# A change to a kernel

A Trainium2 kernel in Tile. Each change is traced through the code before it is run; then its result is given, and at the end why.

## The inputs

The reference program's inputs, by name, type and shape:

~~~text
x: float32 [64, 64, 128]
ctx_1024: float32 [64, 64, 128]
mask_BxSx1_ff1: float32 [64, 64, 1]
mask_BxSx1024_bf0: bool [64, 64, 128]
mask_Bx1xSxS2_if1: int32 [64, 1, 64, 64]
mask_Bx1xSxS2_ik0: int32 [64, 1, 64, 64]
L0_xattn_content_bias: float32 [16, 64]
L0_xattn_position_bias: float32 [16, 64]
L0_xattn_Wq: float32 [128, 1024]
L0_xattn_Wk: float32 [128, 1024]
L0_xattn_Wv: float32 [128, 1024]
L0_xattn_Wr: float32 [128, 1024]
L0_xattn_Wo: float32 [1024, 128]
L0_xattn_ln1_g: float32 [128]
L0_xattn_ln1_b: float32 [128]
L0_xattn_W1: float32 [128, 512]
L0_xattn_b1: float32 [512]
L0_xattn_W2: float32 [512, 128]
L0_xattn_b2: float32 [128]
L0_xattn_ln2_g: float32 [128]
L0_xattn_ln2_b: float32 [128]
L1_xattn_msa_Wv: float32 [8, 8]
L1_xattn_msa_Wk: float32 [8, 8]
L1_xattn_msa_Wq: float32 [8, 8]
L1_xattn_msa_Wo: float32 [128, 128]
L1_xattn_msa_bo: float32 [128]
L1_xattn_ca_Wv: float32 [8, 8]
L1_xattn_ca_Wk: float32 [8, 8]
L1_xattn_ca_Wq: float32 [8, 8]
L1_xattn_ca_Wo: float32 [128, 128]
L1_xattn_ca_bo: float32 [128]
L1_xattn_ff_W1: float32 [512, 128]
L1_xattn_ff_b1: float32 [512]
L1_xattn_ff_W2: float32 [128, 512]
L1_xattn_ff_b2: float32 [128]
L1_xattn_ln1_g: float32 [128]
L1_xattn_ln1_b: float32 [128]
L1_xattn_ln2_g: float32 [128]
L1_xattn_ln2_b: float32 [128]
L1_xattn_ln3_g: float32 [128]
L1_xattn_ln3_b: float32 [128]
L2_xattn_Wt: float32 [128, 128]
L2_xattn_bt: float32 [128]
L2_xattn_Wv: float32 [128, 128]
L2_xattn_bv: float32 [128]
L2_xattn_Wg: float32 [128, 256]
L2_xattn_bg: float32 [128]
L2_xattn_gamma: float32 [128]
L2_xattn_beta: float32 [128]
L3_xattn_sa_ln_g: float32 [128]
L3_xattn_sa_ln_b: float32 [128]
L3_xattn_sa_in_w: float32 [384, 128]
L3_xattn_sa_in_b: float32 [384]
L3_xattn_sa_out_w: float32 [128, 128]
L3_xattn_sa_out_b: float32 [128]
L3_xattn_ca_q_ln_g: float32 [128]
L3_xattn_ca_q_ln_b: float32 [128]
L3_xattn_ca_kv_ln_g: float32 [128]
L3_xattn_ca_kv_ln_b: float32 [128]
L3_xattn_ca_in_w: float32 [384, 128]
L3_xattn_ca_in_b: float32 [384]
L3_xattn_ca_out_w: float32 [128, 128]
L3_xattn_ca_out_b: float32 [128]
L3_xattn_moe_ln_g: float32 [128]
L3_xattn_moe_ln_b: float32 [128]
L3_xattn_router_w: float32 [8, 128]
L3_xattn_router_b: float32 [8]
L3_xattn_e_fc1_w: float32 [8, 512, 128]
L3_xattn_e_fc1_b: float32 [8, 512]
L3_xattn_e_fc2_w: float32 [8, 128, 512]
L3_xattn_e_fc2_b: float32 [8, 128]
~~~

## The kernel

This version passes the check below. Parts that the changes do not touch are left out, as marked.

~~~python
from contextlib import ExitStack
import concourse.bass as bass
import concourse.tile as tile
from concourse import mybir
from concourse.masks import make_identity
from concourse._compat import with_exitstack
F32 = mybir.dt.float32
I32 = mybir.dt.int32
U8 = mybir.dt.uint8
AF = mybir.ActivationFunctionType
ALU = mybir.AluOpType
AX = mybir.AxisListType
P = 128
B = 64
S = 64
D = 128
NB = 8
T = NB * S
NBLK = T // P
NG = B // NB
NP = 8
NE = 8
NFC = 4
NEG = -1.0e30
EPS = 1e-5
_C = {}
_n = 0
for _name, _w in [
    ("cb", 8), ("pb", 8), ("l0_b1", 4), ("npm", 32), ("l1_b1", 4), ("bt", 1), ("bv", 1),
    ("sa_g", 1), ("sa_b", 1), ("cq_g", 1), ("cq_b", 1), ("ckv_g", 1), ("ckv_b", 1),
    ("moe_g", 1), ("moe_b", 1), ("sa_in_b", 3), ("ca_in_b", 3), ("fc1_b", 32),
]:
    _C[_name] = (_n, _n + _w)
    _n += _w
NCOL = _n
_ROWS = [
# ... lines 37 to 41 left out
_R = {name: i * P for i, name in enumerate(_ROWS)}
_RB = len(_ROWS) * P
NROW = _RB + NE
@with_exitstack
def kernel_body(ctx: ExitStack, tc: tile.TileContext, a: dict, out: bass.AP):
    nc = tc.nc
    const = ctx.enter_context(tc.tile_pool(name="const", bufs=1))
    dram = ctx.enter_context(tc.tile_pool(name="dram", bufs=5, space=bass.MemoryType.DRAM))
    pools = {}
    def ctile(shape, name, dtype=F32):
        return const.tile(shape, dtype, tag=name, name=name)
    def wtile(shape, tag, bufs, dtype=F32):
        return pools["work"].tile(shape, dtype, tag=tag, bufs=bufs, name=tag)
    def pmm(name="mm"):
        return pools["psm"].tile([P, 512], F32, tag="mm", name=name)
    class stage:
        def __init__(self, name, **psum):
            self.name, self.psum = name, psum
        def __enter__(self):
            self.stack = ExitStack()
            enter = self.stack.enter_context
            pools["work"] = enter(tc.tile_pool(name=f"{self.name}_work", bufs=2))
            for k, n in self.psum.items():
                pools[k] = enter(tc.tile_pool(name=f"{self.name}_{k}", bufs=n, space=bass.MemoryType.PSUM))
        def __exit__(self, *e):
            self.stack.close()
    def v3(ap, n):
        return ap.rearrange("p (a b) -> p a b", a=n)
    def last(ap, n):
        return ap.unsqueeze(2).to_broadcast([ap.shape[0], ap.shape[1], n])
    def mid(ap, n):
        return ap.unsqueeze(1).to_broadcast([ap.shape[0], n, ap.shape[1]])
    def drive(work):
        running, wait, at = [], 0, 0
        while at < len(work) or running:
            if at < len(work) and wait <= 0:
                start, wait = work[at]
                running.append(start())
                at += 1
            wait -= 1
            for gen in list(running):
                if next(gen, "end") == "end":
                    running.remove(gen)
    cols = ctile([P, NCOL], "cols")
    nc.sync.dma_start(cols, a["cols"])
    def col(name, i=0):
        at = _C[name][0] + i
        return cols[:, at : at + 1]
    rows = ctile([P, NROW], "rows")
    def row(name, n=P):
        at = _R[name] if name != "rb" else _RB
        return rows[:, at : at + n]
    ident = ctile([P, P], "ident")
    make_identity(nc, ident[:, :])
    nhalf = ctile([P, NBLK], "nhalf")
    nc.gpsimd.memset(nhalf, -0.5)
    xs = [ctile([P, T], f"x{g}") for g in range(NG)]
    def transpose4(src):
        pt = pmm("tr4")
        for k in range(NBLK):
            nc.tensor.transpose(pt[:, k * P : (k + 1) * P], src[:, k * P : (k + 1) * P], ident)
        return pt
    def turned(src, tag="T", bufs=5):
        pt = transpose4(src)
        t = wtile([P, T], tag, bufs)
        nc.scalar.copy(t, pt)
        return t
    def normalise(dst, src, npm=None):
        st = wtile([P, NBLK, 6], "st6", 4)
        mv = wtile([P, NBLK, 2], "mv", 4)
        rs = wtile([P, NBLK], "rs", 4)
        for k in range(NBLK):
            nc.vector.bn_stats(st[:, k, :], src[:, k * P : (k + 1) * P])
        for k in range(NBLK):
            nc.vector.bn_aggr(mv[:, k, :], st[:, k, :])
        nc.vector.tensor_scalar(
            rs, mv[:, :, 1:2].rearrange("p a b -> p (a b)"), EPS, None, ALU.add
        )
        nc.gpsimd.tensor_tensor(rs, rs, nhalf, ALU.pow)
        if npm is not None:
            nc.gpsimd.tensor_tensor(rs, rs, npm, ALU.mult)
        if npm is None:
            nm = wtile([P, NBLK], "nmr", 4)
            nc.vector.scalar_tensor_tensor(
                nm, mv[:, :, 0:1].rearrange("p a b -> p (a b)"), -1.0, rs, op0=ALU.mult, op1=ALU.mult
            )
        yield
        for k in range(NBLK):
            ks = slice(k * P, (k + 1) * P)
            if npm is None:
                nc.scalar.activation(
                    dst[:, ks], src[:, ks], AF.Identity, scale=rs[:, k : k + 1], bias=nm[:, k : k + 1]
                )
            else:
                nc.vector.tensor_scalar(
                    dst[:, ks], src[:, ks], mv[:, k, 0:1], rs[:, k : k + 1], ALU.subtract, ALU.mult
                )
    def affine(dst, src, g, b, npm=None):
        nc.gpsimd.tensor_tensor(v3(dst[:, :], NBLK), v3(src[:, :], NBLK), mid(row(g), NBLK), ALU.mult)
        if npm is None:
            nc.gpsimd.tensor_tensor(v3(dst[:, :], NBLK), v3(dst[:, :], NBLK), mid(row(b), NBLK), ALU.add)
        else:
            for k in range(NBLK):
                nc.vector.scalar_tensor_tensor(
                    dst[:, k * P : (k + 1) * P], row(b), npm[:, k : k + 1],
                    dst[:, k * P : (k + 1) * P], op0=ALU.mult, op1=ALU.add,
                )
    def add_row(t, r):
        r = row(r) if isinstance(r, str) else r
        nc.gpsimd.tensor_tensor(v3(t[:, :], NBLK), v3(t[:, :], NBLK), mid(r, NBLK), ALU.add)
    def project(srcT, w):
        ps = pmm("proj")
        nc.tensor.matmul(ps if srcT.ndim == 2 else v3(ps[:, :], NB), lhsT=w, rhs=srcT, start=True, stop=True)
        return ps
    def tokens_by(srcT, w, n=1):
        ps = pmm("tok")
        for k in range(NBLK):
            for c in range(n):
                nc.tensor.matmul(
                    ps[:, k * P : (k + 1) * P],
                    lhsT=srcT(c)[:, k * P : (k + 1) * P],
                    rhs=w(c),
                    start=(c == 0),
                    stop=(c == n - 1),
                )
        return ps
    def hidden(srcT, w1, b1, hs, cs):
        for c in cs:
            ps = project(srcT, w1[:, c * P : (c + 1) * P])
            h = wtile([P, T], "h1", 6)
            if c % 2:
                nc.scalar.activation(h, ps, AF.Relu, bias=col(b1, c))
            else:
                nc.vector.tensor_scalar(h, ps, col(b1, c), 0.0, ALU.add, ALU.max)
            hs.append(h)
    def first_layer():
        wq0 = wtile([P, 1024], "wq0", 1)
        wk0 = wtile([P, 1024], "wk0", 1)
        wv0 = wtile([P, 1024], "wv0", 1)
        wo0 = wtile([P, NP, D], "wo0", 1)
        rT = wtile([P, NP, P], "rT", 1)
        w1_0 = wtile([P, 512], "w1_0", 1)
        w2_0 = wtile([P, NFC, D], "w2_0", 1)
        wr0 = [wtile([P, 512], "h1", 6) for _ in range(2)]
        peT = wtile([P, P], "peT", 1)
        pb8 = wtile([P, NP], "pb8", 1)
        cb8 = wtile([P, NP], "cb8", 1)
        nc.sync.dma_start(wq0, a["wq0"])
        nc.scalar.dma_start(peT, a["peT"])
        for h in range(2):
            nc.scalar.dma_start(wr0[h], a["wr0"][:, h * 512 : (h + 1) * 512])
        pb, cb = (cols[:, _C[k][0] : _C[k][1]] for k in ("pb", "cb"))
        nc.vector.tensor_scalar(pb8, pb, 0.125, None, ALU.mult)
        nc.vector.tensor_scalar(cb8, cb, 0.125, None, ALU.mult)
        groups = {}
        def load(g):
            kv = wtile([P, NB, 2, S], "kv", 3)
            for j, name in ((1, "xT"), (0, "ctxT")):
                nc.sync.dma_start(
                    kv[:, :, j, :],
                    a[name][:, g * T : (g + 1) * T].rearrange("d (b i) -> d b i", i=S),
                )
            m8 = wtile([P, NBLK, P], "m8", 1, U8)
            maskb = wtile([P, NBLK, P], "mb0", 2)
            nc.sync.dma_start(
                m8, a["mask0"][g * NB : (g + 1) * NB].rearrange("(k b) q j -> (b q) k j", b=2)
            )
            nc.vector.tensor_scalar(maskb, m8, NEG, None, ALU.mult)
            groups[g] = {"kv": kv, "maskb": maskb}
# ... lines 211 to 223 left out
        def rel(p, q):
# ... lines 225 to 246 left out
            scr = dram.tile([8, P * (P + 1)], F32, tag="scr", name="scr")
# ... lines 248 to 260 left out
        def keys(p, kv):
            kT = wtile([P, NB, P], "kT0", 3)
            for hb in range(2):
                hs = slice(4 * hb, 4 * hb + 4)
                psk = pmm("psk")
                nc.tensor.matmul(
                    psk, lhsT=wk0[:, p * P : (p + 1) * P],
                    rhs=kv[:, hs, :, :].rearrange("p b c i -> p (b c i)"),
                    start=True, stop=True,
                )
                nc.scalar.copy(kT[:, hs, :], v3(psk[:, :], 4))
            return kT
# ... lines 273 to 305 left out
                nm = wtile([P, NBLK], "nm", 6)
# ... lines 307 to 318 left out
        def weights_turned(ss):
            pTs = []
            for r in range(2):
                pt = pmm("pt0")
                for k in range(NBLK):
                    nc.tensor.transpose(pt[:, k * P : (k + 1) * P], ss[r][:, k, :], ident)
                pT = wtile([P, T], "pT", 4)
                nc.vector.tensor_copy(pT, pt)
                pTs.append(pT)
            return pTs
        def products(pTs, v):
            av = pmm("av0")
            for b in range(NB):
                for r in range(2):
                    rp = slice(64 * r, 64 * r + 64)
                    nc.tensor.matmul(
                        av[rp, b * S : (b + 1) * S],
                        lhsT=v[:, b, rp],
                        rhs=pTs[r][:, b * S : (b + 1) * S],
                        start=True,
                        stop=True,
                    )
            cx = wtile([P, T], "cx", 2)
            nc.vector.tensor_copy(cx, av)
            return cx
# ... lines 344 to 364 left out
        held = {}
        ends = []
        REL, KEY, SOFT, VAL = 5, 3, 2, 1
        for t in range(-REL, n):
# ... lines 369 to 388 left out
            if live:
                g, p = divmod(t, NP)
                if p == 0:
                    acc = pools["psa"].tile([P, T], F32, tag="acc", name="acc")
# ... lines 393 to 409 left out
    def other_layers():
# ... lines 411 to 419 left out
        fc2b = wtile([NE, D], "fc2b", 1)
# ... lines 421 to 445 left out
        for i, name in enumerate(("sa_in_b", "ca_in_b")):
            nc.vector.tensor_scalar(bkm[:, i, :], m4, col(name, 1), None, ALU.mult)
        obias = wtile([P, 2, D], "obias", 1)
        bvb = wtile([P, 2, P], "bvb", 1)
        for i, name in enumerate(("sa_in_b", "ca_in_b")):
            nc.vector.tensor_copy(bvb[:, i, :], col(name, 2).to_broadcast([P, P]))
            pob = pmm("pob")
            nc.tensor.matmul(pob[:, 0:D], lhsT=bvb[:, i, :], rhs=wo3[:, i, :], start=True, stop=True)
            nc.vector.tensor_tensor(
                obias[:, i, :], pob[:, 0:D], row(("sa_ob", "ca_ob")[i]), ALU.add
            )
        desc = wtile([P, NE], "desc", 1)
        for e in range(NE):
            nc.gpsimd.memset(desc[:, e : e + 1], float(NE - e))
        vbs = [wtile([P, NB, 8, 18], f"vb{i}", 1) for i in range(3)]
        turn = [0]
        for vb in vbs:
            nc.gpsimd.memset(vb, 0.0)
            nc.gpsimd.memset(vb[0:64, :, :, 8:9], 1.0)
            nc.gpsimd.memset(vb[64:128, :, :, 17:18], 1.0)
        cts = {}
        def ctx_of(g, phase):
            key = (g, phase)
            if key not in cts:
                ct = wtile([P, NB, S], "ctx", 4)
                nc.sync.dma_start(
                    ct, a["ctxT"][:, g * T : (g + 1) * T].rearrange("d (b i) -> d b i", i=S)
                )
                cts[key] = ct
            return cts[key]
        def load_mask(g, name):
            mi = wtile([P, NBLK, S], "mi", 2, I32)
            nc.sync.dma_start(
                mi, a[name][g * NB : (g + 1) * NB].rearrange("(r t) o q k -> (t q) (r o) k", t=2)
            )
            mb = wtile([P, NBLK, S], "mb", 3)
            nc.vector.tensor_scalar(mb, mi, 0.0, NEG, ALU.is_equal, ALU.mult)
            return mb
        def small_heads(qT, kvT, wq, wk, wv, wo, scale, bias=None, maskb=None):
            psk = project(kvT, wk)
# ... lines 486 to 505 left out
            vb = None
            def scores(hb):
                sc = [pmm("sc") for _ in range(4)]
                for pl in range(2):
# ... lines 510 to 540 left out
            def values():
# ... lines 542 to 555 left out
                for jj in range(2):
                    pp = slice(64 * jj, 64 * jj + 64)
                    dst = vb[pp, :, :, 9 * jj : 9 * jj + 8]
                    src = psv[pp, :].rearrange("p (b h e) -> p b h e", b=NB, e=8)
                    nc.scalar.copy(dst, src)
                return vb
            def turn_weights(u):
                for gl in range(2):
                    n = 2 * u + gl
                    s = ss.pop(n)
                    pt = pmm("pt")
                    for i in range(4):
                        nc.tensor.transpose(
                            pt[:, i * P : (i + 1) * P],
                            s[:, 2 * i : 2 * i + 2, :].rearrange("p j k -> p (j k)"),
                            ident,
                        )
                    pT = wtile([P, 512], "pT", 8)
                    nc.scalar.activation(pT, pt, AF.Exp, scale=scale)
                    pTs[n] = pT
            def products(hb):
                av = pmm("av")
                for pl in range(2):
                    for g in range(4):
                        for s2 in range(2):
                            at = pl * 144 + (2 * g + s2) * 18
                            for b2 in range(2):
                                src = (2 * pl + s2) * P + b2 * S
                                nc.tensor.matmul(
                                    av[64 * b2 : 64 * b2 + 64, at : at + 18],
                                    lhsT=pTs[4 * hb + g][:, src : src + S],
                                    rhs=vb[:, 4 * hb + 2 * pl + b2, 2 * g + s2, :],
                                    start=True,
                                    stop=True,
                                )
                av4 = av[:, 0:288].rearrange("p (k c) -> p k c", c=9)
                rec = wtile([P, 32], "rec", 4)
                nc.vector.reciprocal(rec, av4[:, :, 8:9].rearrange("p k c -> p (k c)"))
                nc.vector.tensor_tensor(
                    o[:, hb * 256 : (hb + 1) * 256].rearrange("p (k c) -> p k c", c=8),
                    av4[:, :, 0:8],
                    last(rec[:, :], 8),
                    ALU.mult,
                )
# ... lines 600 to 618 left out
            yield tokens_by(lambda c: oT, lambda c: wo)
        def residual_ln(x, ps, g, b):
            z = wtile([P, T], "z", 3)
            nc.vector.tensor_tensor(z, ps, x, ALU.add)
            yield from normalise(z, z)
            affine(x, z, g, b)
        def attention(*args, **kw):
            ps = None
            for ps in small_heads(*args, **kw):
                if ps is None:
                    yield
            return ps
        sc1 = 1.0 / float(D) ** 0.5
        sc3 = 1.0 / float(8) ** 0.5
        def self1(g):
            x = xs[g]
            mb = load_mask(g, "mask_tgt")
            xT = turned(x)
            add_row(x, "msa_bo")
            yield
            ps = yield from attention(
                xT[:, :], v3(xT[:, :], NB), bd[:, 2, :], bd[:, 1, :], bd[:, 0, :], wo1[:, 0, :], sc1, maskb=mb
            )
            yield from residual_ln(x, ps, "l1_g1", "l1_be1")
        def cross1(g):
            x = xs[g]
            mb = load_mask(g, "mask_src")
            ct = ctx_of(g, 1)
            yT = turned(x)
            add_row(x, "ca_bo")
            yield
            ps = yield from attention(
                yT[:, :], ct, bd[:, 5, :], bd[:, 4, :], bd[:, 3, :], wo1[:, 1, :], sc1, maskb=mb
            )
            yield from residual_ln(x, ps, "l1_g2", "l1_be2")
        def forward1(g):
            x = xs[g]
            yT = turned(x)
            add_row(x, "ff_b2")
            yield
            hs = []
            hidden(yT, ff1, "l1_b1", hs, range(2))
            yield
            hidden(yT, ff1, "l1_b1", hs, range(2, 4))
            yield
            ps = tokens_by(lambda c: hs[c], lambda c: ff2[:, c, :], NFC)
            yield from residual_ln(x, ps, "l1_g3", "l1_be3")
        def layer2(g):
# ... lines 667 to 670 left out
            pool = wtile([P, NB], "pool", 2)
            nc.vector.tensor_reduce(pool, ct, axis=AX.X, op=ALU.add)
            nc.vector.tensor_scalar(pool, pool, 1.0 / S, None, ALU.mult)
            yield
            pv = pmm("pv")
            nc.tensor.matmul(pv[0:NB, 0:D], lhsT=pool, rhs=wv, start=True, stop=True)
            vp = wtile([NB, D], "vp", 3)
            nc.vector.tensor_tensor(vp, pv[0:NB, 0:D], row("l2_bv")[0:NB, :], ALU.add)
            pv2 = pmm("pv2")
            nc.tensor.matmul(pv2[:, 0:NB], lhsT=wv, rhs=pool, start=True, stop=True)
            vpT = wtile([P, NB], "vpT", 2)
            nc.vector.tensor_scalar(vpT, pv2[:, 0:NB], col("bv"), None, ALU.add)
            ptp = project(xT, wt)
            tpT = wtile([P, T], "T", 5)
            nc.scalar.activation(tpT, ptp, AF.Identity, bias=col("bt"))
            yield
            pa = pmm("pa")
            nc.tensor.matmul(pa[0:NB, :], lhsT=vpT, rhs=tpT, start=True, stop=True)
            eye = last(ident[0:NB, 0:NB], S)
            rwd = wtile([NB, NB, S], "rwd", 2)
            nc.vector.tensor_tensor(rwd, v3(pa[0:NB, :], NB), eye, ALU.mult)
            ag = wtile([NB, S], "ag", 2)
            nc.vector.tensor_reduce(ag, rwd.rearrange("p b l -> p l b"), axis=AX.X, op=ALU.add)
            yield
            am = wtile([NB, 2], "am", 2)
            nc.vector.tensor_reduce(am[:, 0:1], ag, axis=AX.X, op=ALU.max)
            nc.vector.tensor_scalar(ag, ag, am[:, 0:1], None, ALU.subtract)
            nc.scalar.activation(ag, ag, AF.Exp, scale=2.0, accum_out=am[:, 1:2])
            yield
            nc.vector.reciprocal(am[:, 1:2], am[:, 1:2])
            nc.vector.tensor_scalar(ag, ag, am[:, 1:2], None, ALU.mult)
            nc.vector.tensor_tensor(rwd, mid(ag[:, :], NB), eye, ALU.mult)
            rw2 = rwd.rearrange("p b l -> p (b l)")
            yield
            pw = pmm("pw")
            nc.tensor.matmul(pw, lhsT=vp, rhs=rw2, start=True, stop=True)
            wvT = wtile([P, T], "T", 5)
            nc.scalar.copy(wvT, pw)
            pw2 = pmm("pw2")
            for k in range(NBLK):
                nc.tensor.matmul(
                    pw2[:, k * P : (k + 1) * P], lhsT=rw2[:, k * P : (k + 1) * P], rhs=vp, start=True, stop=True
                )
            wvt = wtile([P, T], "oT", 2)
            nc.scalar.copy(wvt, pw2)
            yield
            pg = tokens_by(lambda c: (tpT, wvT)[c], lambda c: (wgt, wgv)[c], 2)
            gt = wtile([P, T], "z", 3)
            nc.vector.tensor_tensor(v3(gt[:, :], NBLK), v3(pg[:, :], NBLK), mid(row("l2_bg"), NBLK), ALU.add)
            yield
            nc.scalar.activation(gt, gt, AF.Tanh, scale=0.5)
            nc.vector.tensor_scalar(gt, gt, 0.5, 0.5, ALU.mult, ALU.add)
            nc.gpsimd.tensor_tensor(gt, gt, wvt, ALU.mult)
            yield
            nc.vector.tensor_tensor(gt, gt, x, ALU.add)
            yield from normalise(gt, gt)
            affine(x, gt, "l2_ga", "l2_be")
        def ln_turned(src, g, b, dst=None):
            z = wtile([P, T], "z", 3)
            yield from normalise(z, src)
            yield
            pt = transpose4(z)
            t = wtile([P, T], "T", 5) if dst is None else dst
            nc.scalar.activation(t, pt, AF.Identity, scale=col(g), bias=col(b))
            return t
        def self3(g):
            x = xs[g]
            qT = yield from ln_turned(x, "sa_g", "sa_b")
            add_row(x, obias[:, 0, :])
            yield
            ps = yield from attention(
                qT[:, :], v3(qT[:, :], NB), in3[:, 0, 0:D], in3[:, 0, D : 2 * D], in3[:, 0, 2 * D :],
                wo3[:, 0, :], sc3, bias=0,
            )
            nc.vector.tensor_tensor(x, ps, x, ALU.add)
        def cross3(g):
            x = xs[g]
            ct = ctx_of(g, 3)
            pc = transpose4(ct.rearrange("p b i -> p (b i)"))
            cz = wtile([P, T], "cz", 2)
            nc.scalar.copy(cz, pc)
            yield
            kvT = yield from ln_turned(cz, "ckv_g", "ckv_b")
            yield
            qT = yield from ln_turned(x, "cq_g", "cq_b")
            add_row(x, obias[:, 1, :])
            yield
            ps = yield from attention(
                qT[:, :], v3(kvT[:, :], NB), in3[:, 1, 0:D], in3[:, 1, D : 2 * D], in3[:, 1, 2 * D :],
                wo3[:, 1, :], sc3, bias=1,
            )
            nc.vector.tensor_tensor(x, ps, x, ALU.add)
            yield
            hT = pools["mid"].tile([P, T], F32, tag=f"hT{g}", name=f"hT{g}")
            yield from ln_turned(x, "moe_g", "moe_b", hT)
            yield
            gates = router(g, hT)
            yield
            pgt = pmm("pgt")
            for k in range(NBLK):
                nc.tensor.transpose(pgt[0:NE, k * P : (k + 1) * P], gates[:, k, :], ident)
            gT = wtile([NE, T], "gT", 2)
            nc.vector.tensor_copy(gT, pgt[0:NE, :])
            yield
            pb = tokens_by(lambda c: gT, lambda c: fc2b)
            nc.vector.tensor_tensor(x, pb, x, ALU.add)
            done[g] = hT, gates
        def router(g, hT):
            pl = pmm("pl")
            for k in range(NBLK):
                nc.tensor.matmul(
                    pl[:, k * NE : (k + 1) * NE], lhsT=hT[:, k * P : (k + 1) * P], rhs=rw, start=True, stop=True
                )
            lg = wtile([P, NBLK, NE], "lg", 1)
            nc.vector.tensor_tensor(lg, v3(pl[:, 0 : NBLK * NE], NBLK), mid(row("rb", NE), NBLK), ALU.add)
            tops, hots = [], []
            cand = wtile([P, NBLK, NE], "cand", 1)
            ci = wtile([P, NBLK], "ci", 1)
            for n in range(2):
                top = wtile([P, NBLK], f"top{n}", 1)
                hot = wtile([P, NBLK, NE], f"hot{n}", 1)
                nc.vector.tensor_reduce(top, lg, axis=AX.X, op=ALU.max)
                nc.vector.tensor_tensor(cand, lg, last(top[:, :], NE), ALU.is_equal)
                nc.vector.tensor_tensor(cand, cand, mid(desc[:, :], NBLK), ALU.mult)
                nc.vector.tensor_reduce(ci, cand, axis=AX.X, op=ALU.max)
                nc.vector.tensor_tensor(hot, cand, last(ci[:, :], NE), ALU.is_equal)
                if n == 0:
                    nc.vector.scalar_tensor_tensor(lg, hot, NEG, lg, op0=ALU.mult, op1=ALU.add)
                tops.append(top)
                hots.append(hot)
            e2 = wtile([P, NBLK], "e2", 1)
            g1 = wtile([P, NBLK], "g1", 1)
            nc.vector.tensor_tensor(e2, tops[1], tops[0], ALU.subtract)
            nc.scalar.activation(e2, e2, AF.Exp)
            nc.vector.tensor_scalar(g1, e2, 1.0, None, ALU.add)
            nc.vector.reciprocal(g1, g1)
            nc.vector.tensor_tensor(e2, e2, g1, ALU.mult)
            gates = pools["mid"].tile([P, NBLK, NE], F32, tag=f"gates{g}", name=f"gates{g}")
            nc.vector.tensor_tensor(gates, hots[0], last(g1[:, :], NE), ALU.mult)
            nc.vector.tensor_tensor(hots[1], hots[1], last(e2[:, :], NE), ALU.mult)
            nc.vector.tensor_tensor(gates, gates, hots[1], ALU.add)
            return gates
        work = []
        for phase, lag in ((self1, 4), (cross1, 4), (forward1, 2), (layer2, 2), (self3, 4), (cross3, 4)):
            work += [((lambda f=phase, g=g: f(g)), lag) for g in range(NG)]
        drive(work)
    def experts():
        for e in range(NE):
            f1 = wtile([P, 512], "fc1", 2)
            f2 = wtile([P, NFC, D], "fc2", 2)
            nc.sync.dma_start(f1, a["fc1"][e])
            nc.sync.dma_start(f2, a["fc2"][e].rearrange("(f c) d -> c f d", c=P))
            for g in range(NG):
                x = xs[g]
                hT, gates = done[g]
                hs = []
                for c in range(NFC):
                    ps = project(hT, f1[:, c * P : (c + 1) * P])
                    h = wtile([P, T], "h1", 8)
                    nc.scalar.activation(h, ps, AF.Gelu, bias=col("fc1_b", e * NFC + c))
                    hs.append(h)
                po = tokens_by(lambda c: hs[c], lambda c: f2[:, c, :], NFC)
                for k in range(NBLK):
                    ks = slice(k * P, (k + 1) * P)
                    nc.vector.scalar_tensor_tensor(
                        x[:, ks], po[:, ks], gates[:, k, e : e + 1], x[:, ks], op0=ALU.mult, op1=ALU.add
                    )
                if e == NE - 1:
                    nc.sync.dma_start(
                        out[g * NBLK : (g + 1) * NBLK].rearrange("k p d -> p k d"), v3(x[:, :], NBLK)
                    )
    done = {}
    with stage("l0", psm=7, psa=1):
        first_layer()
    pools["mid"] = ctx.enter_context(tc.tile_pool(name="mid", bufs=1))
    with stage("att", psm=8):
        other_layers()
    with stage("moe", psm=8):
        experts()
def kernel(**inputs):
    import numpy as np
    import concourse.bacc as _bacc
    from concourse.bass_utils import run_bass_kernel_spmd as _run
    i = {k: np.asarray(v) for k, v in inputs.items()}
    L0, L1, L2, L3 = ({k[9:]: v for k, v in i.items() if k.startswith(f"L{n}_xattn_")} for n in range(4))
    def by_part(v):
        return np.asarray(v).reshape(-1, P).T
    c = {
        "cb": by_part(L0["content_bias"]), "pb": by_part(L0["position_bias"]),
# ... lines 860 to 881 left out
    arrays = {
# ... lines 883 to 892 left out
        "bd": np.stack([np.tile(L1[n].T, (16, 1)) for n in names], axis=1),
# ... lines 894 to 903 left out
    aps = {
        k[3:]: nc.dram_tensor(k, v.shape, mybir.dt.from_np(v.dtype), kind="ExternalInput").ap()
        for k, v in arrays.items()
    }
    out = nc.dram_tensor("out_0", (B * S // P, P, D), F32, kind="ExternalOutput").ap()
# ... lines 909 to 913 left out
~~~

## The check

Each version is built for the chip and then run in the instruction-level simulator with its race detector on. The run must end, and the outputs must be finite and agree with the reference within bounds. A version can fail by a data race, a semaphore race, a deadlock, NaN or inf, wrong values, a read of memory that it has not written, or a refusal by the build. The simulator fills memory that was never written with NaN and refuses most reads of bytes that still belong to an earlier tile. Tile gives a tile its slot at its first write; tiles of one tag take their slots in the order in which the code first writes them, while other ready work may be reordered; a deadlock over slots is found when the kernel is built. The race detector takes semaphore waits and drains, with what follows from them, as order. Queue order serves between TensorE's matmuls and transposes, except in the row-tile case below; on another engine it does not order a compute instruction's write after an earlier compute instruction's read, whatever the distance. It also counts as data races, when nothing orders them, two engines on one PSUM bank and 32-partition quadrant, reads included; two matmuls from different row tiles of one tiling mode into one bank and quadrant; and two Pool instructions in which different Q7 cores both read or both write the same 16 partitions, the cores being counted from each operand's start partition. A wait on an engine's compute instruction covers its earlier compute instructions. Most reads of SBUF or PSUM bytes last written under another tensor's name are refused, padding included.

## Change 1, to the kernel above

~~~diff
--- before.py
+++ after.py
@@ -2,11 +2,12 @@
 import concourse.bass as bass
 import concourse.tile as tile
 from concourse import mybir
-from concourse.masks import make_identity
+from concourse.masks import make_identity, make_upper_triangular
 from concourse._compat import with_exitstack
 F32 = mybir.dt.float32
 I32 = mybir.dt.int32
 U8 = mybir.dt.uint8
+U32 = mybir.dt.uint32
 AF = mybir.ActivationFunctionType
 ALU = mybir.AluOpType
 AX = mybir.AxisListType
@@ -21,6 +22,9 @@
 NP = 8
 NE = 8
 NFC = 4
+REGION = B * S // P + 1
+NSLOT = 2 * B * S // P + NE
+ROWW = D + 4
 NEG = -1.0e30
 EPS = 1e-5
 _C = {}
@@ -96,17 +100,17 @@
     nhalf = ctile([P, NBLK], "nhalf")
     nc.gpsimd.memset(nhalf, -0.5)
     xs = [ctile([P, T], f"x{g}") for g in range(NG)]
-    def transpose4(src):
+    def transpose4(src, width=D):
         pt = pmm("tr4")
         for k in range(NBLK):
-            nc.tensor.transpose(pt[:, k * P : (k + 1) * P], src[:, k * P : (k + 1) * P], ident)
+            nc.tensor.transpose(pt[:, k * P : (k + 1) * P], src[:, k * width : k * width + D], ident)
         return pt
-    def turned(src, tag="T", bufs=5):
+    def turned(src, tag="T", bufs=4):
         pt = transpose4(src)
         t = wtile([P, T], tag, bufs)
         nc.scalar.copy(t, pt)
         return t
-    def normalise(dst, src, npm=None):
+    def normalise(dst, src, npm=None, width=D):
         st = wtile([P, NBLK, 6], "st6", 4)
         mv = wtile([P, NBLK, 2], "mv", 4)
         rs = wtile([P, NBLK], "rs", 4)
@@ -130,7 +134,8 @@
             ks = slice(k * P, (k + 1) * P)
             if npm is None:
                 nc.scalar.activation(
-                    dst[:, ks], src[:, ks], AF.Identity, scale=rs[:, k : k + 1], bias=nm[:, k : k + 1]
+                    dst[:, k * width : k * width + D], src[:, ks], AF.Identity,
+                    scale=rs[:, k : k + 1], bias=nm[:, k : k + 1],
                 )
             else:
                 nc.vector.tensor_scalar(
@@ -146,6 +151,12 @@
                     dst[:, k * P : (k + 1) * P], row(b), npm[:, k : k + 1],
                     dst[:, k * P : (k + 1) * P], op0=ALU.mult, op1=ALU.add,
                 )
+    LANDED = mybir.DependencyInfo(mybir.DependencyClass.Sync, mybir.DependencyReason.DATA)
+    def value(engine, ap, most):
+        return nc.values_load(
+            ap, engines=[engine.engine], min_val=0, max_val=most,
+            skip_runtime_bounds_check_because="the table is made of counts and clamped to this range",
+        )
     def add_row(t, r):
         r = row(r) if isinstance(r, str) else r
         nc.gpsimd.tensor_tensor(v3(t[:, :], NBLK), v3(t[:, :], NBLK), mid(r, NBLK), ALU.add)
@@ -168,7 +179,7 @@
     def hidden(srcT, w1, b1, hs, cs):
         for c in cs:
             ps = project(srcT, w1[:, c * P : (c + 1) * P])
-            h = wtile([P, T], "h1", 6)
+            h = wtile([P, T], "h1", 4)
             if c % 2:
                 nc.scalar.activation(h, ps, AF.Relu, bias=col(b1, c))
             else:
@@ -182,7 +193,7 @@
         rT = wtile([P, NP, P], "rT", 1)
         w1_0 = wtile([P, 512], "w1_0", 1)
         w2_0 = wtile([P, NFC, D], "w2_0", 1)
-        wr0 = [wtile([P, 512], "h1", 6) for _ in range(2)]
+        wr0 = [wtile([P, 512], "h1", 4) for _ in range(2)]
         peT = wtile([P, P], "peT", 1)
         pb8 = wtile([P, NP], "pb8", 1)
         cb8 = wtile([P, NP], "cb8", 1)
@@ -457,7 +468,31 @@
         desc = wtile([P, NE], "desc", 1)
         for e in range(NE):
             nc.gpsimd.memset(desc[:, e : e + 1], float(NE - e))
-        vbs = [wtile([P, NB, 8, 18], f"vb{i}", 1) for i in range(3)]
+        tri = wtile([P, P], "tri", 1)
+        make_upper_triangular(nc, tri[:, :], diag=False)
+        ones = wtile([P, P], "ones", 1)
+        nc.gpsimd.memset(ones, 1.0)
+        toki = wtile([P, NG * NBLK], "toki", 1, I32)
+        nc.gpsimd.iota(toki, pattern=[[P, NG * NBLK]], base=B * S, channel_multiplier=1)
+        tok = wtile([P, NG * NBLK], "tok", 1)
+        nc.vector.tensor_copy(tok, toki)
+        bases = {0: wtile([P, NE], "base0", 1)}
+        basei = wtile([P, NE], "basei", 1, I32)
+        nc.gpsimd.iota(basei, pattern=[[REGION * P, NE]], base=0, channel_multiplier=0)
+        nc.vector.tensor_copy(bases[0], basei)
+        pad = wtile([P, ROWW], "pad", 1)
+        padi = wtile([P, 1], "padi", 1, I32)
+        nc.gpsimd.iota(padi, pattern=[[0, 1]], base=2 * B * S, channel_multiplier=1)
+        nc.gpsimd.memset(pad, 0.0)
+        nc.vector.tensor_copy(pad[:, D : D + 1], padi)
+        nc.gpsimd.memset(pad[:, D + 1 : D + 2], -1.0)
+        for e in range(NE + 1):
+            n = REGION if e < NE else 1
+            nc.sync.dma_start(
+                hrows[e * REGION * P : (e * REGION + n) * P, :].rearrange("(k p) c -> p k c", p=P),
+                mid(pad[:, :], n),
+            )
+        vbs = [wtile([P, NB, 8, 18], f"vb{i}", 1) for i in range(2)]
         turn = [0]
         for vb in vbs:
             nc.gpsimd.memset(vb, 0.0)
@@ -467,7 +502,7 @@
         def ctx_of(g, phase):
             key = (g, phase)
             if key not in cts:
-                ct = wtile([P, NB, S], "ctx", 4)
+                ct = wtile([P, NB, S], "ctx", 3)
                 nc.sync.dma_start(
                     ct, a["ctxT"][:, g * T : (g + 1) * T].rearrange("d (b i) -> d b i", i=S)
                 )
@@ -570,7 +605,7 @@
                             s[:, 2 * i : 2 * i + 2, :].rearrange("p j k -> p (j k)"),
                             ident,
                         )
-                    pT = wtile([P, 512], "pT", 8)
+                    pT = wtile([P, 512], "pT", 7)
                     nc.scalar.activation(pT, pt, AF.Exp, scale=scale)
                     pTs[n] = pT
             def products(hb):
@@ -681,7 +716,7 @@
             vpT = wtile([P, NB], "vpT", 2)
             nc.vector.tensor_scalar(vpT, pv2[:, 0:NB], col("bv"), None, ALU.add)
             ptp = project(xT, wt)
-            tpT = wtile([P, T], "T", 5)
+            tpT = wtile([P, T], "T", 4)
             nc.scalar.activation(tpT, ptp, AF.Identity, bias=col("bt"))
             yield
             pa = pmm("pa")
@@ -704,7 +739,7 @@
             yield
             pw = pmm("pw")
             nc.tensor.matmul(pw, lhsT=vp, rhs=rw2, start=True, stop=True)
-            wvT = wtile([P, T], "T", 5)
+            wvT = wtile([P, T], "T", 4)
             nc.scalar.copy(wvT, pw)
             pw2 = pmm("pw2")
             for k in range(NBLK):
@@ -730,7 +765,7 @@
             yield from normalise(z, src)
             yield
             pt = transpose4(z)
-            t = wtile([P, T], "T", 5) if dst is None else dst
+            t = wtile([P, T], "T", 4) if dst is None else dst
             nc.scalar.activation(t, pt, AF.Identity, scale=col(g), bias=col(b))
             return t
         def self3(g):
@@ -747,7 +782,7 @@
             x = xs[g]
             ct = ctx_of(g, 3)
             pc = transpose4(ct.rearrange("p b i -> p (b i)"))
-            cz = wtile([P, T], "cz", 2)
+            cz = wtile([P, T], "cz", 1)
             nc.scalar.copy(cz, pc)
             yield
             kvT = yield from ln_turned(cz, "ckv_g", "ckv_b")
@@ -761,88 +796,264 @@
             )
             nc.vector.tensor_tensor(x, ps, x, ALU.add)
             yield
-            hT = pools["mid"].tile([P, T], F32, tag=f"hT{g}", name=f"hT{g}")
-            yield from ln_turned(x, "moe_g", "moe_b", hT)
-            yield
-            gates = router(g, hT)
-            yield
-            pgt = pmm("pgt")
-            for k in range(NBLK):
-                nc.tensor.transpose(pgt[0:NE, k * P : (k + 1) * P], gates[:, k, :], ident)
-            gT = wtile([NE, T], "gT", 2)
-            nc.vector.tensor_copy(gT, pgt[0:NE, :])
-            yield
-            pb = tokens_by(lambda c: gT, lambda c: fc2b)
-            nc.vector.tensor_tensor(x, pb, x, ALU.add)
-            done[g] = hT, gates
-        def router(g, hT):
+            zx = wtile([P, NBLK, ROWW], "zx", 2)
+            yield from normalise(zx.rearrange("p k c -> p (k c)"), x, width=ROWW)
+            yield
+            pt = transpose4(zx.rearrange("p k c -> p (k c)"), ROWW)
+            hT = wtile([P, T], "T", 4)
+            nc.scalar.activation(hT, pt, AF.Identity, scale=col("moe_g"), bias=col("moe_b"))
+            yield
+            yield from router(g, hT, x, zx)
+        def router(g, hT, x, zx):
             pl = pmm("pl")
             for k in range(NBLK):
                 nc.tensor.matmul(
                     pl[:, k * NE : (k + 1) * NE], lhsT=hT[:, k * P : (k + 1) * P], rhs=rw, start=True, stop=True
                 )
-            lg = wtile([P, NBLK, NE], "lg", 1)
+            lg = wtile([P, NBLK, NE], "lg", 2)
             nc.vector.tensor_tensor(lg, v3(pl[:, 0 : NBLK * NE], NBLK), mid(row("rb", NE), NBLK), ALU.add)
             tops, hots = [], []
-            cand = wtile([P, NBLK, NE], "cand", 1)
-            ci = wtile([P, NBLK], "ci", 1)
+            cand = wtile([P, NBLK, NE], "cand", 2)
+            ci = wtile([P, NBLK], "ci", 2)
             for n in range(2):
-                top = wtile([P, NBLK], f"top{n}", 1)
-                hot = wtile([P, NBLK, NE], f"hot{n}", 1)
+                top = wtile([P, NBLK], f"top{n}", 2)
+                hot = wtile([P, NBLK, NE], f"hot{n}", 2)
                 nc.vector.tensor_reduce(top, lg, axis=AX.X, op=ALU.max)
                 nc.vector.tensor_tensor(cand, lg, last(top[:, :], NE), ALU.is_equal)
                 nc.vector.tensor_tensor(cand, cand, mid(desc[:, :], NBLK), ALU.mult)
                 nc.vector.tensor_reduce(ci, cand, axis=AX.X, op=ALU.max)
                 nc.vector.tensor_tensor(hot, cand, last(ci[:, :], NE), ALU.is_equal)
                 if n == 0:
+                    nc.vector.tensor_scalar(
+                        zx[:, :, D + 1 : D + 2].rearrange("p k c -> p (k c)"), ci, -1.0, float(NE),
+                        ALU.mult, ALU.add,
+                    )
                     nc.vector.scalar_tensor_tensor(lg, hot, NEG, lg, op0=ALU.mult, op1=ALU.add)
                 tops.append(top)
                 hots.append(hot)
-            e2 = wtile([P, NBLK], "e2", 1)
-            g1 = wtile([P, NBLK], "g1", 1)
+            yield
+            both = wtile([P, NBLK, NE], "both", 2)
+            nc.vector.tensor_tensor(both, hots[0], hots[1], ALU.add)
+            pr = pmm("pr")
+            b2 = both.rearrange("p k e -> p (k e)")
+            nc.tensor.matmul(pr[:, 0 : NBLK * NE], lhsT=tri, rhs=b2, start=True, stop=True)
+            nc.tensor.matmul(pr[:, 64 : 64 + NBLK * NE], lhsT=ones, rhs=b2, start=True, stop=True)
+            e2 = wtile([P, NBLK], "e2", 2)
+            g1 = wtile([P, NBLK], "g1", 2)
             nc.vector.tensor_tensor(e2, tops[1], tops[0], ALU.subtract)
             nc.scalar.activation(e2, e2, AF.Exp)
+            before = wtile([P, NBLK, NE], "before", 2)
+            nc.vector.tensor_copy(before[:, 0, :], bases[g])
+            for k in range(NBLK):
+                if k + 1 < NBLK:
+                    dst = before[:, k + 1, :]
+                else:
+                    dst = bases[g + 1] = endbase if g == NG - 1 else wtile([P, NE], "base", 2)
+                nc.vector.tensor_tensor(
+                    dst, before[:, k, :], pr[:, 64 + k * NE : 64 + (k + 1) * NE], ALU.add
+                )
+            nc.vector.tensor_tensor(before, before, v3(pr[:, 0 : NBLK * NE], NBLK), ALU.add)
+            yield
             nc.vector.tensor_scalar(g1, e2, 1.0, None, ALU.add)
             nc.vector.reciprocal(g1, g1)
             nc.vector.tensor_tensor(e2, e2, g1, ALU.mult)
-            gates = pools["mid"].tile([P, NBLK, NE], F32, tag=f"gates{g}", name=f"gates{g}")
+            def meta(c):
+                return zx[:, :, D + c : D + c + 1].rearrange("p k c -> p (k c)")
+            nc.vector.tensor_copy(meta(0), tok[:, g * NBLK : (g + 1) * NBLK])
+            nc.vector.tensor_copy(meta(2), e2)
+            nc.vector.tensor_tensor(meta(3), g1, e2, ALU.subtract)
+            for n in range(2):
+                nc.vector.tensor_tensor(cand, hots[n], before, ALU.mult)
+                to = wtile([P, NBLK], "to", 4, U32)
+                nc.vector.tensor_reduce(ci, cand, axis=AX.X, op=ALU.add)
+                nc.vector.tensor_copy(to, ci)
+                for k in range(NBLK):
+                    sc = nc.gpsimd.indirect_dma_start(
+                        out=hrows[:, :], out_offset=bass.IndirectOffsetOnAxis(ap=to[:, k : k + 1], axis=0),
+                        in_=zx[:, k, :], in_offset=None,
+                    )
+                    tc.add_to_no_dep_group("rows", sc.ins)
+                    if done["scatters"]:
+                        tc.declare_no_dep(sc.ins, group="rows", reason="each row has one writer")
+                    done["scatters"].append(sc.ins)
+            yield
+            gates = wtile([P, NBLK, NE], "gates", 2)
             nc.vector.tensor_tensor(gates, hots[0], last(g1[:, :], NE), ALU.mult)
             nc.vector.tensor_tensor(hots[1], hots[1], last(e2[:, :], NE), ALU.mult)
             nc.vector.tensor_tensor(gates, gates, hots[1], ALU.add)
-            return gates
+            yield
+            pgt = pmm("pgt")
+            for k in range(NBLK):
+                nc.tensor.transpose(pgt[0:NE, k * P : (k + 1) * P], gates[:, k, :], ident)
+            gT = wtile([NE, T], "gT", 2)
+            nc.vector.tensor_copy(gT, pgt[0:NE, :])
+            yield
+            pb = tokens_by(lambda c: gT, lambda c: fc2b)
+            nc.vector.tensor_tensor(x, pb, x, ALU.add)
+        fb = cols[:, _C["fc1_b"][0] : _C["fc1_b"][1]].rearrange("p (e c) -> p c e", c=NFC)
+        pfb = pmm("pfb")
+        for c in range(NFC):
+            nc.tensor.transpose(pfb[0:NE, c * P : (c + 1) * P], fb[:, c, :], ident)
+        nc.vector.tensor_copy(fc1bT, v3(pfb[0:NE, :], NFC))
         work = []
         for phase, lag in ((self1, 4), (cross1, 4), (forward1, 2), (layer2, 2), (self3, 4), (cross3, 4)):
             work += [((lambda f=phase, g=g: f(g)), lag) for g in range(NG)]
         drive(work)
+        done["base"] = bases[NG]
     def experts():
-        for e in range(NE):
-            f1 = wtile([P, 512], "fc1", 2)
-            f2 = wtile([P, NFC, D], "fc2", 2)
-            nc.sync.dma_start(f1, a["fc1"][e])
-            nc.sync.dma_start(f2, a["fc2"][e].rearrange("(f c) d -> c f d", c=P))
-            for g in range(NG):
-                x = xs[g]
-                hT, gates = done[g]
-                hs = []
-                for c in range(NFC):
-                    ps = project(hT, f1[:, c * P : (c + 1) * P])
-                    h = wtile([P, T], "h1", 8)
-                    nc.scalar.activation(h, ps, AF.Gelu, bias=col("fc1_b", e * NFC + c))
-                    hs.append(h)
-                po = tokens_by(lambda c: hs[c], lambda c: f2[:, c, :], NFC)
-                for k in range(NBLK):
-                    ks = slice(k * P, (k + 1) * P)
-                    nc.vector.scalar_tensor_tensor(
-                        x[:, ks], po[:, ks], gates[:, k, e : e + 1], x[:, ks], op0=ALU.mult, op1=ALU.add
-                    )
-                if e == NE - 1:
-                    nc.sync.dma_start(
-                        out[g * NBLK : (g + 1) * NBLK].rearrange("k p d -> p k d"), v3(x[:, :], NBLK)
-                    )
-    done = {}
+        base = done["base"]
+        cnt = wtile([P, NE], "cnt", 1)
+        nc.vector.tensor_tensor(cnt, base, start, ALU.subtract)
+        cmp = wtile([P, NE, REGION - 1], "cmp", 1)
+        nc.vector.tensor_tensor(
+            cmp, last(cnt[:, :], REGION - 1), mid(limit[:, :], NE), ALU.is_gt
+        )
+        nb = wtile([P, NE], "nb", 1)
+        nc.vector.tensor_reduce(nb, cmp, axis=AX.X, op=ALU.add)
+        cum = wtile([P, NE], "cum", 1)
+        nc.vector.tensor_copy(cum[:, 0:1], nb[:, 0:1])
+        for e in range(1, NE):
+            nc.vector.tensor_tensor(cum[:, e : e + 1], cum[:, e - 1 : e], nb[:, e : e + 1], ALU.add)
+        past = wtile([P, NSLOT, NE], "past", 1)
+        nc.vector.tensor_tensor(past, last(index[:, :], NE), mid(cum[:, :], NSLOT), ALU.is_ge)
+        eb = wtile([P, NSLOT], "eb", 1)
+        nc.vector.tensor_reduce(eb, past, axis=AX.X, op=ALU.add)
+        nc.vector.tensor_tensor(past, past, mid(nb[:, :], NSLOT), ALU.mult)
+        jb = wtile([P, NSLOT], "jb", 1)
+        nc.vector.tensor_reduce(jb, past, axis=AX.X, op=ALU.add)
+        nc.vector.tensor_tensor(jb, index, jb, ALU.subtract)
+        rb = wtile([P, NSLOT], "rb", 1)
+        nc.vector.scalar_tensor_tensor(rb, eb, float(REGION), jb, op0=ALU.mult, op1=ALU.add)
+        nc.vector.tensor_scalar(rb, rb, float(NE * REGION), float(P), ALU.min, ALU.mult)
+        table = wtile([1, 2, NSLOT], "table", 1, I32)
+        nc.vector.tensor_copy(table[:, 0, :], rb[0:1, :])
+        nc.vector.tensor_scalar(
+            table[:, 1, :], eb[0:1, :], float(NE - 1), 1024.0, ALU.min, ALU.mult
+        )
+        hot = wtile([NE, NSLOT], "hotb", 1)
+        nc.vector.tensor_scalar(hot, eb[0:NE, :], lane[0:NE, :], None, ALU.is_equal)
+        pb = pmm("pb")
+        for c in range(NFC):
+            nc.tensor.matmul(
+                pb[:, c * NSLOT : (c + 1) * NSLOT], lhsT=fc1bT[:, c, :], rhs=hot, start=True, stop=True
+            )
+        hb = wtile([P, NFC, NSLOT], "hbias", 1)
+        nc.vector.tensor_copy(hb, v3(pb[:, 0 : NFC * NSLOT], NFC))
+        held = {}
+        def load(i):
+            rows_in = wtile([P, ROWW], "rin", 8)
+            at = value(nc.sync, table[0:1, 0, i : i + 1], NE * REGION * P)
+            ld = nc.sync.dma_start(rows_in, hrows[bass.ds(at, P), :])
+            for sc in done["scatters"]:
+                tc.add_manual_dep(ld.ins, sc.name, LANDED, reason="all rows are in place")
+            held[i] = {"in": rows_in}
+        def turn(i):
+            h = held[i]
+            rows_in = h["in"]
+            pt = pmm("xt")
+            nc.tensor.transpose(pt[:, 0:P], rows_in[:, 0:D], ident)
+            h["x"] = wtile([P, P], "xT", 3)
+            nc.vector.tensor_scalar(h["x"], pt[:, 0:P], col("moe_g"), col("moe_b"), ALU.mult, ALU.add)
+            m = wtile([P, 2], "m", 6)
+            h["to"] = wtile([P, 1], "to", 6, U32)
+            nc.vector.tensor_tensor(m[:, 0:1], rows_in[:, D + 1 : D + 2], eb[:, i : i + 1], ALU.is_equal)
+            nc.vector.tensor_scalar(
+                h["to"], m[:, 0:1], float(-B * S), rows_in[:, D : D + 1], ALU.mult, ALU.add
+            )
+            nc.vector.tensor_scalar(
+                m[:, 1:2], m[:, 0:1], rows_in[:, D + 3 : D + 4], rows_in[:, D + 2 : D + 3], ALU.mult, ALU.add
+            )
+            h["gate"] = m[:, 1:2]
+        def first(i):
+            h = held[i]
+            h["e"] = value(nc.tensor, table[0:1, 1, i : i + 1], (NE - 1) * 1024)
+            ps = pmm("f1")
+            nc.tensor.matmul(ps, lhsT=h["x"], rhs=fcw[:, bass.ds(h["e"], 512)], start=True, stop=True)
+            h["u"] = wtile([P, 512], "u", 3)
+            nc.vector.tensor_copy(h["u"], ps)
+        def hidden_turned(i):
+            h = held[i]
+            pt = pmm("ht")
+            for c in range(NFC):
+                nc.tensor.transpose(pt[:, c * P : (c + 1) * P], h["u"][:, c * P : (c + 1) * P], ident)
+            h["h"] = wtile([P, 512], "hT", 3)
+            for c in range(NFC):
+                nc.scalar.activation(
+                    h["h"][:, c * P : (c + 1) * P], pt[:, c * P : (c + 1) * P], AF.Gelu,
+                    bias=hb[:, c, i : i + 1],
+                )
+        def second(i):
+            h = held.pop(i)
+            po = pmm("f2")
+            for c in range(NFC):
+                nc.tensor.matmul(
+                    po[:, 0:D], lhsT=h["h"][:, c * P : (c + 1) * P],
+                    rhs=fcw[:, bass.ds(h["e"] + (512 + c * D), D)],
+                    start=(c == 0), stop=(c == NFC - 1),
+                )
+            y = wtile([P, D], "y", 6)
+            nc.vector.tensor_scalar(y, po[:, 0:D], h["gate"], None, ALU.mult)
+            st = nc.gpsimd.indirect_dma_start(
+                out=yrows[:, :], out_offset=bass.IndirectOffsetOnAxis(ap=h["to"], axis=0),
+                in_=y, in_offset=None,
+            )
+            tc.add_to_no_dep_group("results", st.ins)
+            if results:
+                tc.declare_no_dep(st.ins, group="results", reason="each row has one writer")
+            results.append(st.ins)
+        results = []
+        for t in range(-4, NSLOT + 2):
+            if t + 4 < NSLOT:
+                load(t + 4)
+            if 0 <= t - 1 < NSLOT:
+                hidden_turned(t - 1)
+            if 0 <= t < NSLOT:
+                first(t)
+            if 0 <= t - 2 < NSLOT:
+                second(t - 2)
+            if 0 <= t + 1 < NSLOT:
+                turn(t + 1)
+        for g in range(NG):
+            ys = []
+            for k in range(2):
+                y = wtile([P, NBLK, D], f"yk{k}", 3)
+                at = k * B * S + g * T
+                ld = (nc.sync, nc.scalar)[k].dma_start(
+                    y, yrows[at : at + T, :].rearrange("(k p) d -> p k d", p=P)
+                )
+                for st in results:
+                    tc.add_manual_dep(ld.ins, st.name, LANDED, reason="all results are in place")
+                ys.append(y)
+            o = wtile([P, NBLK, D], "o", 3)
+            nc.gpsimd.tensor_tensor(o, ys[0], v3(xs[g][:, :], NBLK), ALU.add)
+            nc.vector.tensor_tensor(o, o, ys[1], ALU.add)
+            nc.sync.dma_start(out[g * NBLK : (g + 1) * NBLK].rearrange("k p d -> p k d"), o)
+    done = {"scatters": []}
     with stage("l0", psm=7, psa=1):
         first_layer()
     pools["mid"] = ctx.enter_context(tc.tile_pool(name="mid", bufs=1))
+    def mtile(shape, name, dtype=F32):
+        return pools["mid"].tile(shape, dtype, tag=name, name=name)
+    hrows = dram.tile([(NE * REGION + 1) * P, ROWW], F32, tag="hrows", name="hrows", bufs=1)
+    yrows = dram.tile([2 * B * S + P, D], F32, tag="yrows", name="yrows", bufs=1)
+    fcw = mtile([P, NE * 1024], "fcw")
+    for e in range(NE):
+        nc.scalar.dma_start(fcw[:, e * 1024 : e * 1024 + 512], a["fc1"][e])
+        nc.scalar.dma_start(
+            v3(fcw[:, e * 1024 + 512 : (e + 1) * 1024], NFC), a["fc2"][e].rearrange("(f c) d -> c f d", c=P)
+        )
+    start = mtile([P, NE], "start")
+    limit = mtile([P, REGION - 1], "limit")
+    index = mtile([P, NSLOT], "index")
+    lane = mtile([P, 1], "lane")
+    for dst, step, n, mult in (
+        (start, REGION * P, NE, 0), (limit, P, REGION - 1, 0), (index, 1, NSLOT, 0), (lane, 0, 1, 1)
+    ):
+        it = mtile([P, n], f"iota{n}", I32)
+        nc.gpsimd.iota(it, pattern=[[step, n]], base=0, channel_multiplier=mult)
+        nc.vector.tensor_copy(dst, it)
+    endbase = mtile([P, NE], "endbase")
+    fc1bT = mtile([NE, NFC, P], "fc1bT")
     with stage("att", psm=8):
         other_layers()
     with stage("moe", psm=8):
~~~

### Trace

1. The diff, hunk by hunk.
 - Imports and constants: REGION = 4096/128+1 = 33, NSLOT = 2·32+8 = 72, ROWW = 132.
 - `transpose4` and `normalise` gain `width`.
 - `value` loads registers from SBUF.
 - Ring sizes: "T" 5→4, "h1" 6→4, "ctx" 4→3, "pT" 8→7, "cz" 2→1, `vbs` 3→2.
 - other_layers gains `tri`, `ones`, `tok`, `bases`, `pad`, and nine pad DMAs into `hrows`.
 - cross3 and router: `zx` rows, prefix counts in bank "pr", scatters into `hrows` under no-dep group "rows", and `fc1bT`.
 - experts: block table, 72 block passes with dynamic loads, scatters into `yrows` under group "results", then a final gather.
 - Setup gains `hrows`, `yrows`, `fcw`, iota constants and `endbase`.

2. Are all `hrows` bytes written before a read? For e=0..7 the pad DMA covers rows e·4224 to e·4224+4223. For e=8 it covers 33792..33919. The tile has (8·33+1)·128 = 33920 rows, so coverage is complete. `pad` columns 0..127, 130 and 131 are 0, column 128 is 8192+p and column 129 is -1.

3. Is `zx` full before its scatter? `normalise(..., width=ROWW)` writes k·132..k·132+127, at most 524 of 528. `meta(0)`, `meta(2)` and `meta(3)` write columns 128, 130 and 131. The `n == 0` branch writes column 129 as 8-ci. `desc` is 8-e, so that value is the first expert. All four metadata columns precede `indirect_dma_start`.

4. Are the positions unique? `tri` is strictly upper. As lhsT it sums k<m, so pr[:,0:32] counts earlier tokens in the block. pr[:,64:96] holds the totals. `before[:,k+1]` adds the totals of block k. For g=0 it starts at e·4224, and the last group writes `endbase`. An expert receives each token at most once, so at most 4096 rows, inside 4224. Both matmuls write disjoint columns of one bank, each complete in a single matmul, so a cleared has_written bit costs nothing. Row positions stay below 2^24, hence exact. The hrows scatters really have one scatter writer per row.

5. Do the router rings hold? cross3 starts every 4 steps. `cand` and `hots` live about 3 steps after their write and have 2 slots. `base` for g+1 is read by router g+1, whose generator started later by 4 steps. `zx` spans about 5 steps with 2 slots, against 8 steps until reuse. `cz` is written at step 0 and last read at step 2, and the next is written at step 4. The printed spans fit. The "T", "pT" and `vbs` spans depend on small_heads, scores and values, partly left out, and are not judged.

6. Is the block table right? `cmp` compares cnt with 0,128,...,3968, and its sum is ceil(cnt/128). `eb` counts cum ≤ index, and `jb` is index minus the blocks already past. For index 0, eb is 0 if expert 0 has rows, and rb=0. Past all blocks eb=8, rb = min(264+j,264)·128 = 33792, the spare block. The expert offset clamps to 7·1024, and 7168+1024 = 8192 fits `fcw`. `pb` needs 4·72=288 columns, under 512. The iota tags are 8, 32, 72 and 1, all distinct.

7. Are the gates and destinations right? A first-choice row has `m`=1, so `to` = 4096+token-4096 = token, and the gate is e2+(g1-e2)=g1. A second-choice row goes to 4096+token with gate e2. Every row 0..8191 of `yrows` is thus written once, so the final gather sees written data, held back by the manual dependencies on every result. The values close.

8. Are the block-pass rings sound? `rin` is loaded at t+4 and last read by turn at i-1, far under 8 slots. `xT`, `u` and `hT` live one or two trips with 3 slots. `y`, `m` and `to` have 6. Matmul operands are in SBUF, PSUM is read by Vector and Scalar, and the Pool add at the end uses SBUF. Legal as printed.

9. Does the loader see the scatters? `load` adds a LANDED edge from each of the 256 entries of `done["scatters"]`. The first scatter is not declared free of anything, so it keeps its order after the pad writes. Later ones drop only edges inside group "rows", and they issue from the same Pool queue.

10. Does the second group keep its promise, "each row has one writer"? For a pad row, column 129 is -1 and never equals `eb` (0..8), so m=0 and `to` = 8192+p. Rows 8192..8319 are the extra P rows of `yrows`. Within one DMA they are distinct, since p differs. Across DMAs they are not: every partially filled block writes its tail partitions there, and every block past the end writes all 128 rows.

11. How often does this happen? The sum of ceil(cnt_e/128) is at least 64 and at most 71, so slot 71 is always wholly pad. With ordinary counts several experts end partly full, and several trailing slots are wholly pad. If 68 blocks are used, scatters 68, 69, 70 and 71 all write rows 8192..8319 from different `y` tiles.

12. Does anything order those writes? `tc.declare_no_dep(st.ins, group="results", ...)` removes the edge between them. The `y` and `to` slots return after six trips, so scatter 71 waits for scatter 65 at most, not for 70. Both issue from GpSimd. The Trainium skill's DMA page says two DMAs through one queue are not ordered in their writes, and that only the completion semaphore gives order. The later LANDED edges order each scatter against the readers, not against its fellows. The rows are never read and pad results are zero, so the output is unharmed, but two unordered DRAM writes to the same bytes remain.

13. Weighing. Values, coverage and the printed rings close. The fault met first is the write-write overlap on the spare rows of `yrows`, present between neighbouring trailing scatters. The doubt is whether the detector follows indirect destinations or honours the declaration. Forecast: a data race in DRAM, with a pass as the main alternative.

Verdict before the run: it fails with a data race (chance of passing: 45 in 100).

### Result

The version failed with a data race.

~~~text
RaceCondition: Single-core race (core 0)
WRITE(yrows_8714) without proper synchronization with prior op WRITE(yrows_8714) that updates DMASW3_49 to 272, but this WRITE only waited on DMASW3_49 >= 256. Both are SDMA packets (numbered per (queue, engine) ring, over the whole run, in the order their producers registered them): prior is packet #131 on SWDGE queue 0 (qPoolDynamic) engine 2; current is packet #132 on SWDGE queue 0 (qPoolDynamic) engine 2: same ring (engine 2), but no packet from #131 up to (not including) #132 carries DMB or WB, and a bit on the later packet itself orders nothing before it. Remedy: DMB or WB on the earlier [cut]
Prior Instruction I-23185 :  PL DMACopy wait:S[DVE_49]>=3288 out=[dt.float32@yrows_8714_set:[[128, 8320], [1, 128]]] in=[dt.float32@y_23181_set:[[128, 128], [1, 128]], dt.uint32@to_23078_set:[[1, 128], [1, 1]], R[Pool_last_index_23183]] queue=qPoolDynamic mode=Copy oob_is_err=True cce_op=AluOpType.bypass single_packet=False ant_dge_precooked=False  update:S[DMASW3_49]+=16
Current Instruction I-23221 :  PL DMACopy wait:S[DVE_49]>=3291 out=[dt.float32@yrows_8714_set:[[128, 8320], [1, 128]]] in=[dt.float32@y_23217_set:[[128, 128], [1, 128]], dt.uint32@to_23119_set:[[1, 128], [1, 1]], R[Pool_last_index_23219]] queue=qPoolDynamic mode=Copy oob_is_err=True cce_op=AluOpType.bypass single_packet=False ant_dge_precooked=False  update:S[DMASW4_49]+=16
~~~

## Trying a fix

Steps 10 to 12 found it: I-23185 and I-23221, ring packets #131 and #132, scatter slots 67 and 68 after 64 `hrows` scatters. I-23221 waits for DMASW3_49 at 256, not 272. Each slot needs its own spare rows; every real row has one writer. The message is cut.

~~~diff
--- before.py
+++ after.py
@@ -955,9 +955,13 @@
             h["x"] = wtile([P, P], "xT", 3)
             nc.vector.tensor_scalar(h["x"], pt[:, 0:P], col("moe_g"), col("moe_b"), ALU.mult, ALU.add)
-            m = wtile([P, 2], "m", 6)
+            m = wtile([P, 3], "m", 6)
+            nc.vector.tensor_scalar(
+                m[:, 2:3], rows_in[:, D : D + 1], float(2 * B * S), float(i * P), ALU.is_ge, ALU.mult
+            )
+            nc.vector.tensor_tensor(m[:, 2:3], m[:, 2:3], rows_in[:, D : D + 1], ALU.add)
             h["to"] = wtile([P, 1], "to", 6, U32)
             nc.vector.tensor_tensor(m[:, 0:1], rows_in[:, D + 1 : D + 2], eb[:, i : i + 1], ALU.is_equal)
             nc.vector.tensor_scalar(
-                h["to"], m[:, 0:1], float(-B * S), rows_in[:, D : D + 1], ALU.mult, ALU.add
+                h["to"], m[:, 0:1], float(-B * S), m[:, 2:3], ALU.mult, ALU.add
             )
             nc.vector.tensor_scalar(
@@ -1036,5 +1040,5 @@
         return pools["mid"].tile(shape, dtype, tag=name, name=name)
     hrows = dram.tile([(NE * REGION + 1) * P, ROWW], F32, tag="hrows", name="hrows", bufs=1)
-    yrows = dram.tile([2 * B * S + P, D], F32, tag="yrows", name="yrows", bufs=1)
+    yrows = dram.tile([2 * B * S + NSLOT * P, D], F32, tag="yrows", name="yrows", bufs=1)
     fcw = mtile([P, NE * 1024], "fcw")
     for e in range(NE):
~~~

Pad rows of slot i now go to 8192+128i+p, at most 17407 in 17408 rows, so no two scatters share a row and the declaration becomes true. Real tokens are below 8192 and add zero. All numbers stay exact in fp32. The third column of `m` adds 4 bytes per partition, within its padding, and the larger tile is in DRAM. A fault hidden in the last slots or the final gather is the remaining risk, and a small one. Chance of passing: 88 in 100.

The patched version passed the check.

The pass confirms that separate spare rows remove the overlap; the patched version was not run on a chip. It cures the fault and keeps the scatters free of each other, for a larger `yrows` and two more Vector instructions a slot. "scatter slots 67 and 68" is likely only: it takes one packet per scatter on that engine, counted from 0, and no Pool DMA in left-out lines. "Each slot needs its own spare rows" is too strong: waits between the scatters would also serve.

## Why change 1 failed

The deciding rule is the one on the Trainium skill's DMA page: two DMAs through one engine or queue are not ordered in their writes; the completion semaphore orders them. Before the change the experts added into `x` in SBUF, where Tile ordered each write, and no declaration dropped an edge.

Only the checker objects. The final gather reads rows 0..8191 alone, and padding results have gate 0, so by the code no output depends on which write lands last. The failing version on a chip: not run.

The trace in hindsight. The forecast was right, by the real cause. Steps 10 to 12 decided it.

Step 9 is false in "each of the 256 entries of `done["scatters"]`": 8 groups, 2 choices and 4 blocks give 64.

The runs bear on both doubts of step 13: the declaration does not excuse an overlap, and the detector follows the indirect destinations, since the same declaration over rows that no two scatters share passed. Step 5 left the "T", "pT" and `vbs` spans open because of left-out lines; the patched version keeps those ring sizes and passed.

To carry over. When scatters are declared free of each other because each row has one writer, trace the padding indices too: a shared dump row across DMAs breaks the promise even if nothing reads it.
